# # First version: group norm, per-position displacement and separable 3x3 blur with residual add, in raw Bass with loops on four engines

A Trainium2 kernel in raw Bass, reviewed for correctness before it was run.

## The reference

~~~python
import numpy as np
import jax
import jax.numpy as jnp
def _softmax(x, axis=-1):
    return jax.nn.softmax(x, axis=axis)
def _gelu(x):
    return jax.nn.gelu(x, approximate=True)
def _silu(x):
    return jax.nn.silu(x)
def _sigmoid(x):
    return jax.nn.sigmoid(x)
def _layernorm(x, axis=-1, eps=1e-5):
    m = jnp.mean(x, axis=axis, keepdims=True)
    v = jnp.var(x, axis=axis, keepdims=True)
    return (x - m) / jnp.sqrt(v + eps)
def _scatter_add(tgt, idx, src, axis=0):
    return tgt.at[idx].add(src)
def _segment_sum(src, seg, n):
    return jax.ops.segment_sum(src, seg, n)
kernel_name = 'mk_conv_preact_d1_conv_nchw768_4b3d23'
def setup_inputs(seed: int = 0):
    np.random.seed(seed)
    _w = jnp.asarray
    def _rec_inputs():
        import jax
        import jax.numpy as jnp
        _gk = jax.random.key(seed)
        x = -4.65e-05 + 0.9999 * jax.random.normal(jax.random.fold_in(_gk, 1), (16, 768, 64, 64), jnp.float32)
        return x
    x = _rec_inputs()
    def _L0_conv_setup():
        import jax, jax.numpy as jnp
        from jax import lax
        import numpy as np
        H = W = 64
        SCALE = 64.0
        STRIDE = 16
        CHAN_PER_POS = 16
        KSIZE = 3
        SIGMA = 0.5
        BATCH = 16
        def _init_offset_grid():
            offs = []
            n = 3
            for ih in range(-n, n + 1):
                for iw in range(-n, n + 1):
                    if ih == 0 and iw == 0:
                        continue
                    offs.append([iw * STRIDE / SCALE, ih * STRIDE / SCALE])
            return np.array(offs, dtype=np.float32)
        def _displace(x, offset):
            B, C, h, w = x.shape
            F_off = offset.shape[0]
            bind = C // F_off
            off_px = offset * SCALE
            off_int = lax.stop_gradient(jnp.round(off_px))
            sub = off_px - off_int
            dx = jnp.repeat(off_int[:, 0].astype(jnp.int32), bind)
            dy = jnp.repeat(off_int[:, 1].astype(jnp.int32), bind)
            iy = jnp.arange(h)[None, :] - dy[:, None]
            ix = jnp.arange(w)[None, :] - dx[:, None]
            vy = (iy >= 0) & (iy < h)
            vx = (ix >= 0) & (ix < w)
            iyc = jnp.clip(iy, 0, h - 1)
            ixc = jnp.clip(ix, 0, w - 1)
            ch = jnp.arange(C)
            shifted = x[:, ch[:, None, None], iyc[:, :, None], ixc[:, None, :]]
            mask = (vy[:, :, None] & vx[:, None, :]).astype(x.dtype)
            shifted = shifted * mask[None]
            r = jnp.arange(KSIZE, dtype=x.dtype) - KSIZE // 2
            fx = r[None, :]
            fy = r[:, None]
            kx = fx[None] + sub[:, 0][:, None, None]
            ky = fy[None] + sub[:, 1][:, None, None]
            kern = jnp.exp(-(kx * kx + ky * ky) / (2.0 * SIGMA * SIGMA))
            kern = kern / kern.sum(axis=(1, 2), keepdims=True)
            kern_c = jnp.repeat(kern, bind, axis=0)
            out = lax.conv_general_dilated(shifted, kern_c[:, None, :, :], window_strides=(1, 1), padding='SAME', feature_group_count=C, dimension_numbers=('NCHW', 'OIHW', 'NCHW'))
            return out
        key = jax.random.key(seed)
        k1, k2 = jax.random.split(key)
        C = 48 * CHAN_PER_POS
        x = jax.random.normal(k1, (BATCH, C, H, W), dtype=jnp.float32)
        offset = jnp.asarray(_init_offset_grid()) + 0.01 * jax.random.normal(k2, (48, 2), dtype=jnp.float32)
        return {'x': x, 'offset': offset}
    _L0_conv_all = _L0_conv_setup()
    _L0_conv_in = {k: v for k, v in _L0_conv_all.items() if k in ('offset', )}
    del _L0_conv_all
    return {
        "x": x,
        "L0_conv_offset": _L0_conv_in["offset"],
    }
def reference(x, L0_conv_offset):
    import jax
    import jax.numpy as jnp
    def _L0_conv_ref(x, offset):
        import jax, jax.numpy as jnp
        from jax import lax
        import numpy as np
        H = W = 64
        SCALE = 64.0
        STRIDE = 16
        CHAN_PER_POS = 16
        KSIZE = 3
        SIGMA = 0.5
        BATCH = 16
        def _init_offset_grid():
            offs = []
            n = 3
            for ih in range(-n, n + 1):
                for iw in range(-n, n + 1):
                    if ih == 0 and iw == 0:
                        continue
                    offs.append([iw * STRIDE / SCALE, ih * STRIDE / SCALE])
            return np.array(offs, dtype=np.float32)
        def _displace(x, offset):
            B, C, h, w = x.shape
            F_off = offset.shape[0]
            bind = C // F_off
            off_px = offset * SCALE
            off_int = lax.stop_gradient(jnp.round(off_px))
            sub = off_px - off_int
            dx = jnp.repeat(off_int[:, 0].astype(jnp.int32), bind)
            dy = jnp.repeat(off_int[:, 1].astype(jnp.int32), bind)
            iy = jnp.arange(h)[None, :] - dy[:, None]
            ix = jnp.arange(w)[None, :] - dx[:, None]
            vy = (iy >= 0) & (iy < h)
            vx = (ix >= 0) & (ix < w)
            iyc = jnp.clip(iy, 0, h - 1)
            ixc = jnp.clip(ix, 0, w - 1)
            ch = jnp.arange(C)
            shifted = x[:, ch[:, None, None], iyc[:, :, None], ixc[:, None, :]]
            mask = (vy[:, :, None] & vx[:, None, :]).astype(x.dtype)
            shifted = shifted * mask[None]
            r = jnp.arange(KSIZE, dtype=x.dtype) - KSIZE // 2
            fx = r[None, :]
            fy = r[:, None]
            kx = fx[None] + sub[:, 0][:, None, None]
            ky = fy[None] + sub[:, 1][:, None, None]
            kern = jnp.exp(-(kx * kx + ky * ky) / (2.0 * SIGMA * SIGMA))
            kern = kern / kern.sum(axis=(1, 2), keepdims=True)
            kern_c = jnp.repeat(kern, bind, axis=0)
            out = lax.conv_general_dilated(shifted, kern_c[:, None, :, :], window_strides=(1, 1), padding='SAME', feature_group_count=C, dimension_numbers=('NCHW', 'OIHW', 'NCHW'))
            return out
        return _displace(x, offset)
    def _gn(v, G=32, eps=1e-5):
        B_, C_, H_, W_ = v.shape
        g = v.reshape(B_, G, C_ // G, H_, W_)
        m = jnp.mean(g, axis=(2, 3, 4), keepdims=True)
        s = jnp.var(g, axis=(2, 3, 4), keepdims=True)
        return ((g - m) / jnp.sqrt(s + eps)).reshape(v.shape)
    def _ln_c(v, eps=1e-6):
        m = jnp.mean(v, axis=1, keepdims=True)
        s = jnp.var(v, axis=1, keepdims=True)
        return (v - m) / jnp.sqrt(s + eps)
    def _ln_t(v, eps=1e-5):
        m = jnp.mean(v, axis=-1, keepdims=True)
        s = jnp.var(v, axis=-1, keepdims=True)
        return (v - m) / jnp.sqrt(s + eps)
    def _to_tokens(v):
        B_, C_, H_, W_ = v.shape
        return v.reshape(B_, C_, H_ * W_).transpose(0, 2, 1)
    def _from_tokens(t, like):
        B_, C_, H_, W_ = like.shape
        return t.transpose(0, 2, 1).reshape(B_, C_, H_, W_)
    x = x + _L0_conv_ref(_gn(x), L0_conv_offset)
    return x
_drawn_inputs = setup_inputs
def setup_inputs(seed=0):
    import zlib
    import numpy as np
    out = dict(_drawn_inputs(seed))
    spreads = {}
    factors = {}
    for name, (base, spread) in spreads.items():
        noise = np.random.default_rng([zlib.crc32(name.encode()), seed]).standard_normal(out[name].shape)
        drawn = base * np.exp(spread * noise) if base else spread * noise
        out[name] = jnp.asarray(drawn.astype(out[name].dtype))
    for name, factor in factors.items():
        out[name] = (out[name] * factor).astype(out[name].dtype)
    return out
~~~

## The kernel

A first version; none has passed the check yet.

The kernel computes x plus a displaced, Gaussian-blurred copy of its group-normalised self. It holds nine slots of [16 images x 8 channels, 4096 pixels] in SBUF. TensorE sums over each image's partitions, ScalarE makes mean, squares and deviation and copies x minus mean into a zero-padded frame, and VectorE blurs a shifted window of the frame and adds it in place. Shifts are rounded at run time into a table of window kind, source, target and edge column. The window kind selects one of sixteen static shapes, and the reciprocal deviation is folded into the column weights.

~~~python
import concourse.bass as bass
from concourse import mybir
from contextlib import ExitStack
def build(nc, x, offset, out):
    f32 = mybir.dt.float32
    i32 = mybir.dt.int32
    bf16 = mybir.dt.bfloat16
    ALU = mybir.AluOpType
    ACT = mybir.ActivationFunctionType
    P = 128
    BATCH, CHANNELS, H, W = x.shape
    PIX = H * W
    POSITIONS = offset.shape[0]
    TILE_CH = P // BATCH
    TILES = CHANNELS // TILE_CH
    TILES_PER_POSITION = CHANNELS // POSITIONS // TILE_CH
    GROUPS = 32
    GT = TILES // GROUPS
    GROUP_N = GT * TILE_CH * PIX
    SLOT_GROUPS = 3
    SLOTS = SLOT_GROUPS * GT
    ROUNDS = GROUPS // SLOT_GROUPS
    SCALE = 64.0
    EPS = 1e-5
    BANK = 512
    CHUNKS = PIX // BANK
    SIDES = [H, 52, 36, 20]
    LEAST = [0] + [H + 1 - s for s in SIDES[1:]]
    MOST = [a - 1 for a in LEAST[1:]] + [H]
    PAD = max(m + s - H for m, s in zip(MOST, SIDES))
    LEFT = PAD + 1
    PITCH = W + LEFT
    FRAME_ROWS = PAD + H + PAD + 2
    x_tiles = x.rearrange("b (j c) h w -> j b c (h w)", c=TILE_CH)
    out_tiles = out.rearrange("b (j c) h w -> j b c (h w)", c=TILE_CH)
    ctx = ExitStack()
    with ctx:
        def sb(name, shape, dt=f32):
            return ctx.enter_context(nc.sbuf_tensor(name, shape, dt))
        def pb(name, shape, dt=f32):
            return ctx.enter_context(nc.psum_tensor(name, shape, dt))
        def sem(name):
            return ctx.enter_context(nc.semaphore(name))
        xs = sb("xs", [P, SLOTS * PIX + W])
        frame = sb("frame", [P, FRAME_ROWS * PITCH])
        smooth = sb("smooth", [P, PIX])
        same_image = sb("same_image", [P, P])
        unused = sb("unused", [P, PIX], bf16)
        zeros = sb("zeros", [P, H])
        eps = sb("eps", [P, 1])
        neg_mean = sb("neg_mean", [P, SLOT_GROUPS])
        squares = sb("squares", [P, SLOTS])
        std = sb("std", [P, 1])
        var = sb("var", [P, 1])
        rstd0 = sb("rstd0", [P, 1])
        fix = sb("fix", [P, 2])
        rstd = sb("rstd", [P, 1])
        col_w = sb("col_w", [P, 3])
        side_w = sb("side_w", [P, POSITIONS, 2])
        base_w = sb("base_w", [P, POSITIONS, 3])
        table = sb("table", [P, POSITIONS, 4], i32)
        setup = smooth[:, 0:10 * 2 * POSITIONS].rearrange("p (n f a) -> p n f a", n=10, a=2)
        off = setup[:, 0]
        whole = setup[:, 1]
        rest = setup[:, 2]
        tmp = setup[:, 3]
        norm = setup[:, 4]
        kind = setup[:, 5]
        start = setup[:, 6]
        e = setup[:, 7:10]
        KIND, FROM, TO, EDGE = range(4)
        sum_ps = [pb(f"sum_ps{i}", [P, BANK]) for i in range(SLOT_GROUPS)]
        var_ps = pb("var_ps", [P, BANK])
        frame_v = frame[:, :].rearrange("p (r c) -> p r c", c=PITCH)
        frame_image = frame_v[:, PAD:PAD + H, LEFT:LEFT + W]
        loaded = [sem(f"loaded{s}") for s in range(SLOTS)]
        stored = [sem(f"stored{s}") for s in range(SLOTS)]
        offset_loaded = sem("offset_loaded")
        selector_step = sem("selector_step")
        selector_ready = sem("selector_ready")
        zeros_ready = sem("zeros_ready")
        exp_args_ready = sem("exp_args_ready")
        exps_ready = sem("exps_ready")
        setup_step = sem("setup_step")
        table_ready = sem("table_ready")
        sums_ready = sem("sums_ready")
        mean_ready = sem("mean_ready")
        squares_ready = sem("squares_ready")
        var_ready = sem("var_ready")
        std_ready = sem("std_ready")
        frame_copied = sem("frame_copied")
        frame_ready = sem("frame_ready")
        half_smooth = sem("half_smooth")
        smooth_ready = sem("smooth_ready")
        rstd_step = sem("rstd_step")
        col_w_ready = sem("col_w_ready")
        centre_added = sem("centre_added")
        above_added = sem("above_added")
        tile_done = sem("tile_done")
        block = ctx.enter_context(nc.Block())
        def slot_px(s, a=0, b=PIX):
            return xs[:, s * PIX + a:s * PIX + b]
        @block.sync
        def _(sp):
            sp.dma_start(off[:, :, :], offset.partition_broadcast(P)).then_inc(offset_loaded, 16)
            def load(tile, s):
                sp.dma_start(slot_px(s), x_tiles[tile]).then_inc(loaded[s], 16)
            def store(tile, s):
                sp.wait_ge(tile_done, tile + 1)
                sp.dma_start(out_tiles[tile], slot_px(s)).then_inc(stored[s], 16)
            def round_of(k, refills):
                for s in range(SLOTS):
                    store(k * SLOTS + s, s)
                    if 1 <= s <= refills:
                        sp.wait_ge(stored[s - 1], 16 * (k + 1))
                        load((k + 1) * SLOTS + s - 1, s - 1)
                if refills == SLOTS:
                    sp.wait_ge(stored[SLOTS - 1], 16 * (k + 1))
                    load((k + 1) * SLOTS + SLOTS - 1, SLOTS - 1)
            for s in range(SLOTS):
                load(s, s)
            with sp.Fori(0, ROUNDS - 1) as k:
                round_of(k, SLOTS)
            rest_tiles = TILES - ROUNDS * SLOTS
            round_of(ROUNDS - 1, rest_tiles)
            for s in range(rest_tiles):
                store(ROUNDS * SLOTS + s, s)
            for s in range(SLOTS):
                sp.wait_ge(stored[s], 16 * (ROUNDS + (s < rest_tiles)))
        @block.gpsimd
        def _(pool):
            nc.gpsimd.memset(zeros[:, :], 0.0)
            nc.gpsimd.memset(eps[:, :], EPS)
            nc.gpsimd.memset(frame[:, :], 0.0).then_inc(zeros_ready, 1)
            nc.gpsimd.memset(same_image[:, :], 1.0).then_inc(selector_step, 1)
            v = same_image[:, :].rearrange("p (b c) -> p b c", c=TILE_CH)
            pool.wait_ge(selector_step, 1)
            nc.gpsimd.affine_select(out=v, in_=v, compare_op=ALU.is_ge, fill=0.0, base=0,
                                    pattern=[[-TILE_CH, BATCH], [0, TILE_CH]],
                                    channel_multiplier=1).then_inc(selector_step, 1)
            pool.wait_ge(selector_step, 2)
            nc.gpsimd.affine_select(out=v, in_=v, compare_op=ALU.is_ge, fill=0.0, base=TILE_CH - 1,
                                    pattern=[[TILE_CH, BATCH], [0, TILE_CH]],
                                    channel_multiplier=-1).then_inc(selector_ready, 1)
        @block.tensor
        def _(pe):
            pe.wait_ge(selector_ready, 1)
            def sum_tile(b, i, k):
                s = b * GT + i
                pe.wait_ge(loaded[s], 16 * (k + 1))
                for c in range(CHUNKS):
                    last = nc.tensor.matmul(sum_ps[b][:, :], same_image[:, :],
                                            slot_px(s, c * BANK, (c + 1) * BANK),
                                            start=(i == 0 and c == 0), stop=(i == GT - 1 and c == CHUNKS - 1))
                if i == GT - 1:
                    last.then_inc(sums_ready, 1)
            def sum_squares(group, b):
                pe.wait_ge(squares_ready, GT * (group + 1))
                for i in range(GT):
                    s = b * GT + i
                    last = nc.tensor.matmul(var_ps[:, 0:1], same_image[:, :], squares[:, s:s + 1],
                                            start=(i == 0), stop=(i == GT - 1))
                last.then_inc(var_ready, 1)
            def group_of(k, b, first=False):
                sum_tile(b, 0, k)
                if not first:
                    sum_squares(k * SLOT_GROUPS + b - 1, (b - 1) % SLOT_GROUPS)
                for i in range(1, GT):
                    sum_tile(b, i, k)
            for b in range(SLOT_GROUPS):
                group_of(0, b, first=(b == 0))
            with pe.Fori(1, ROUNDS) as k:
                for b in range(SLOT_GROUPS):
                    group_of(k, b)
            left = GROUPS - ROUNDS * SLOT_GROUPS
            for b in range(left):
                group_of(ROUNDS, b)
            sum_squares(GROUPS - 1, left - 1)
        @block.scalar
        def _(act):
            act.wait_ge(exp_args_ready, 1)
            nc.scalar.activation(e[:, :, :, :], e[:, :, :, :], ACT.Exp, scale=-2.0).then_inc(exps_ready, 1)
            act.wait_ge(zeros_ready, 1)
            act.wait_ge(table_ready, 1)
            def mean(group, b):
                act.wait_ge(sums_ready, group + 1)
                nc.scalar.activation(sum_ps[b][:, :], sum_ps[b][:, :], ACT.Copy, scale=-1.0 / GROUP_N,
                                     accum_out=neg_mean[:, b:b + 1]).then_inc(mean_ready, 1)
            def square(b, i):
                s = b * GT + i
                nc.scalar.activation(unused[:, :], slot_px(s), ACT.Square, bias=neg_mean[:, b:b + 1],
                                     accum_out=squares[:, s:s + 1]).then_inc(squares_ready, 1)
            def fill_frame(group, b, i, first=False):
                tile = group * GT + i
                if not first:
                    act.wait_ge(smooth_ready, tile)
                nc.scalar.activation(frame_image, slot_px(b * GT + i).rearrange("p (r c) -> p r c", c=W),
                                     ACT.Identity, bias=neg_mean[:, b:b + 1]).then_inc(frame_copied, 1)
                position = tile // TILES_PER_POSITION
                edge = act.value_load(table[0:1, bass.ds(position, 1), EDGE:EDGE + 1],
                                      min_val=LEFT - 1, max_val=LEFT + W - 1)
                act.wait_ge(frame_copied, tile + 1)
                nc.scalar.activation(frame_v[:, PAD:PAD + H, bass.ds(edge, 1)],
                                     zeros[:, :].rearrange("p (r c) -> p r c", c=1),
                                     ACT.Copy).then_inc(frame_ready, 1)
            def deviation(group):
                act.wait_ge(var_ready, group + 1)
                nc.scalar.activation(std[:, :], var_ps[:, 0:1], ACT.Sqrt, bias=eps[:, :],
                                     scale=1.0 / GROUP_N).then_inc(std_ready, 1)
            def window(group, b, first=False, last=False):
                nb = (b + 1) % SLOT_GROUPS
                fill_frame(group, b, 0, first)
                deviation(group)
                fill_frame(group, b, 1)
                if not last:
                    mean(group + 1, nb)
                    act.wait_ge(mean_ready, group + 2)
                    square(nb, 0)
                    square(nb, 1)
                fill_frame(group, b, 2)
                if not last:
                    square(nb, 2)
            mean(0, 0)
            act.wait_ge(mean_ready, 1)
            for i in range(GT):
                square(0, i)
            for b in range(SLOT_GROUPS):
                window(b, b, first=(b == 0))
            with act.Fori(1, ROUNDS) as k:
                for b in range(SLOT_GROUPS):
                    window(k * SLOT_GROUPS + b, b)
            for g in range(ROUNDS * SLOT_GROUPS, GROUPS):
                window(g, g % SLOT_GROUPS, last=(g == GROUPS - 1))
        @block.vector
        def _(dve):
            steps = [0]
            def chained(ins):
                steps[0] += 1
                ins.then_inc(setup_step, 1)
                dve.wait_ge(setup_step, steps[0])
            V = nc.vector
            dve.wait_ge(offset_loaded, 16)
            FAR, ROUNDER = 1024.0, 1.5 * 2.0 ** 23
            chained(V.tensor_scalar(off[:, :, :], off[:, :, :], SCALE, FAR, ALU.mult, ALU.min))
            chained(V.tensor_scalar(off[:, :, :], off[:, :, :], -FAR, None, ALU.max))
            chained(V.tensor_scalar(whole[:, :, :], off[:, :, :], ROUNDER, None, ALU.add))
            chained(V.tensor_scalar(whole[:, :, :], whole[:, :, :], ROUNDER, None, ALU.subtract))
            chained(V.tensor_tensor(rest[:, :, :], off[:, :, :], whole[:, :, :], ALU.subtract))
            for k in range(3):
                chained(V.tensor_scalar(tmp[:, :, :], rest[:, :, :], float(k - 1), None, ALU.add))
                last = V.tensor_tensor(e[:, k], tmp[:, :, :], tmp[:, :, :], ALU.mult)
                if k < 2:
                    chained(last)
            last.then_inc(exp_args_ready, 1)
            chained(V.tensor_scalar(whole[:, :, :], whole[:, :, :], float(H), -float(H), ALU.min, ALU.max))
            size_d, below, shrink = tmp, norm, start
            chained(V.scalar_tensor_tensor(size_d[:, :, :], whole[:, :, :], -1.0, whole[:, :, :],
                                           ALU.mult, ALU.max))
            for n, least in enumerate(LEAST[1:]):
                step = float(SIDES[n] - SIDES[n + 1])
                to = kind if n == 0 else below
                chained(V.tensor_scalar(to[:, :, :], size_d[:, :, :], float(least), None, ALU.is_ge))
                if n == 0:
                    chained(V.tensor_scalar(shrink[:, :, :], to[:, :, :], step, None, ALU.mult))
                else:
                    chained(V.tensor_tensor(kind[:, :, :], kind[:, :, :], to[:, :, :], ALU.add))
                    chained(V.scalar_tensor_tensor(shrink[:, :, :], to[:, :, :], step, shrink[:, :, :],
                                                   ALU.mult, ALU.add))
            positive, window, edge = below, size_d, off
            chained(V.tensor_scalar(positive[:, :, :], whole[:, :, :], 0.0, None, ALU.is_gt))
            chained(V.tensor_tensor(start[:, :, :], shrink[:, :, :], positive[:, :, :], ALU.mult))
            chained(V.tensor_tensor(window[:, :, :], start[:, :, :], whole[:, :, :], ALU.subtract))
            chained(V.scalar_tensor_tensor(edge[:, :, :], positive[:, :, :], float(W + 1), whole[:, :, :],
                                           ALU.mult, ALU.subtract))
            chained(V.tensor_scalar(table[:, :, EDGE], edge[:, :, 0], float(LEFT - 1), None, ALU.add))
            chained(V.scalar_tensor_tensor(table[:, :, KIND], kind[:, :, 1], float(len(SIDES)),
                                           kind[:, :, 0], ALU.mult, ALU.add))
            chained(V.scalar_tensor_tensor(table[:, :, TO], start[:, :, 1], float(W), start[:, :, 0],
                                           ALU.mult, ALU.add))
            chained(V.scalar_tensor_tensor(edge[:, :, 1], window[:, :, 1], float(PITCH), window[:, :, 0],
                                           ALU.mult, ALU.add))
            V.tensor_scalar(table[:, :, FROM], edge[:, :, 1], float(PAD * PITCH + LEFT), None,
                            ALU.add).then_inc(table_ready, 1)
            dve.wait_ge(exps_ready, 1)
            chained(V.tensor_tensor(norm[:, :, :], e[:, 0], e[:, 1], ALU.add))
            chained(V.tensor_tensor(norm[:, :, :], norm[:, :, :], e[:, 2], ALU.add))
            chained(V.reciprocal(norm[:, :, :], norm[:, :, :]))
            chained(V.reciprocal(tmp[:, :, 0], e[:, 1, :, 0]))
            chained(V.tensor_tensor(side_w[:, :, 0], e[:, 0, :, 0], tmp[:, :, 0], ALU.mult))
            chained(V.tensor_tensor(side_w[:, :, 1], e[:, 2, :, 0], tmp[:, :, 0], ALU.mult))
            chained(V.tensor_tensor(tmp[:, :, 0], e[:, 1, :, 0], norm[:, :, 0], ALU.mult))
            chained(V.tensor_tensor(tmp[:, :, 0], tmp[:, :, 0], norm[:, :, 1], ALU.mult))
            for k in range(3):
                chained(V.tensor_tensor(base_w[:, :, k], e[:, k, :, 1], tmp[:, :, 0], ALU.mult))
            def reciprocal_std(group):
                dve.wait_ge(std_ready, group + 1)
                V.reciprocal(rstd0[:, :], std[:, :]).then_inc(rstd_step, 1)
                V.tensor_scalar(var[:, :], var_ps[:, 0:1], 1.0 / GROUP_N, EPS, ALU.mult,
                                ALU.add).then_inc(rstd_step, 1)
                dve.wait_ge(rstd_step, 5 * group + 2)
                V.tensor_scalar(fix[:, 0:1], var[:, :], rstd0[:, :], rstd0[:, :], ALU.mult,
                                ALU.mult).then_inc(rstd_step, 1)
                dve.wait_ge(rstd_step, 5 * group + 3)
                V.tensor_scalar(fix[:, 1:2], fix[:, 0:1], -0.5, 1.5, ALU.mult, ALU.add).then_inc(rstd_step, 1)
                dve.wait_ge(rstd_step, 5 * group + 4)
                V.tensor_tensor(rstd[:, :], fix[:, 1:2], rstd0[:, :], ALU.mult).then_inc(rstd_step, 1)
                dve.wait_ge(rstd_step, 5 * group + 5)
            def smooth_tile(rows, cols, group, i, tile, position, src, dst):
                def frame_window(shift):
                    v = frame[:, bass.ds(src + shift, rows * PITCH)]
                    return v.rearrange("p (r c) -> p r c", c=PITCH)[:, :, 0:cols]
                def x_window(a, b):
                    v = xs[:, bass.ds(dst + a * W, (b - a) * W)]
                    return v.rearrange("p (r c) -> p r c", c=W)[:, :, 0:cols]
                sm = smooth[:, 0:rows * cols].rearrange("p (r c) -> p r c", c=cols)
                V.scalar_tensor_tensor(sm, frame_window(-1), side_w[:, bass.ds(position, 1), 0], frame_window(0),
                                       ALU.mult, ALU.add).then_inc(half_smooth, 1)
                dve.wait_ge(half_smooth, tile + 1)
                V.scalar_tensor_tensor(sm, frame_window(1), side_w[:, bass.ds(position, 1), 1], sm,
                                       ALU.mult, ALU.add).then_inc(smooth_ready, 1)
                if i == 0:
                    reciprocal_std(group)
                V.tensor_scalar(col_w[:, :], base_w[:, bass.ds(position, 1), :].rearrange("p a k -> p (a k)"),
                                rstd[:, :], None, ALU.mult).then_inc(col_w_ready, 1)
                dve.wait_ge(smooth_ready, tile + 1)
                dve.wait_ge(col_w_ready, tile + 1)
                V.scalar_tensor_tensor(x_window(0, rows), sm, col_w[:, 1:2], x_window(0, rows),
                                       ALU.mult, ALU.add).then_inc(centre_added, 1)
                dve.wait_ge(centre_added, tile + 1)
                V.scalar_tensor_tensor(x_window(1, rows), sm[:, 0:rows - 1], col_w[:, 0:1], x_window(1, rows),
                                       ALU.mult, ALU.add).then_inc(above_added, 1)
                dve.wait_ge(above_added, tile + 1)
                V.scalar_tensor_tensor(x_window(0, rows - 1), sm[:, 1:rows], col_w[:, 2:3], x_window(0, rows - 1),
                                       ALU.mult, ALU.add).then_inc(tile_done, 1)
            def choose(kind_of, low, high, emit):
                if high - low == 1:
                    emit(low)
                    return
                middle = (low + high) // 2
                with dve.If(kind_of < middle):
                    choose(kind_of, low, middle, emit)
                with dve.Else():
                    choose(kind_of, middle, high, emit)
            with dve.Fori(0, GROUPS) as g:
                base = (g % SLOT_GROUPS) * (GT * PIX)
                for i in range(GT):
                    tile = g * GT + i
                    position = tile // TILES_PER_POSITION
                    def entry(n, top):
                        return dve.value_load(table[0:1, bass.ds(position, 1), n:n + 1], min_val=0, max_val=top)
                    kind_of = entry(KIND, len(SIDES) ** 2 - 1)
                    src = entry(FROM, FRAME_ROWS * PITCH)
                    dst = entry(TO, (H - SIDES[-1]) * (W + 1))
                    dve.wait_ge(frame_ready, tile + 1)
                    def emit(code):
                        ky, kx = divmod(code, len(SIDES))
                        rows, cols = SIDES[ky], SIDES[kx]
                        most = (PAD + MOST[ky]) * PITCH + LEFT + MOST[kx]
                        smooth_tile(rows, cols, g, i, tile, position,
                                    src.with_bounds(min_val=1, max_val=most),
                                    (base + i * PIX + dst).with_bounds(min_val=0, max_val=(SLOTS - 1) * PIX + (H - rows) * W + W - cols))
                    choose(kind_of, 0, len(SIDES) ** 2, emit)
def kernel(x, L0_conv_offset):
    import numpy as np
    import concourse.bacc as bacc
    from concourse.bass_utils import run_bass_kernel_spmd
    nc = bacc.Bacc("TRN2", target_bir_lowering=False, num_devices=1)
    arrays = {"x_dram": np.ascontiguousarray(x), "offset_dram": np.ascontiguousarray(L0_conv_offset)}
    aps = [nc.dram_tensor(name, a.shape, mybir.dt.from_np(a.dtype), kind="ExternalInput").ap()
           for name, a in arrays.items()]
    out = nc.dram_tensor("out_dram", x.shape, mybir.dt.float32, kind="ExternalOutput").ap()
    build(nc, *aps, out)
    r = run_bass_kernel_spmd(nc, [arrays], core_ids=[0])
    return r.results[0]["out_dram"]
~~~

## The check

The check is the build for the chip, then a run in the instruction-level simulator with its race detector on. The run must end, and the outputs must be finite and agree with the reference within bounds. The ways it can end:

A. it passes
B. a data race: two accesses to the same memory (SBUF, PSUM or DRAM) that nothing orders, a PSUM bank conflict among them
C. a semaphore race: a wait that different increments can meet, or an increment or clear that is not ordered with a wait and can change what the wait sees
D. deadlock or hang: instructions wait on each other for ever, whether the build finds the cycle, the simulator stops, or the run times out
E. NaN or inf turns up in an output or on the way
F. wrong values: finite, but they differ from the reference by more than the check allows
G. a read of memory that was never written or still holds another tile's data, or an access out of bounds
H. the build refuses the kernel: no space, an operand or instruction that the hardware rules do not allow, or a check of the builder such as low-precision accumulation
I. the chip stops the program with an error

## The review, before the run

**Space.** `xs` takes 147,712 bytes per partition, `frame` 36,040, `smooth` 16,384, `unused` 8,192 and the rest about 2.6 KB. The total is about 210,900 against about 212,800 usable, which is tight but fits. PSUM uses four full banks.

**Slots.** Load k+1 into a slot follows `sp.wait_ge(stored[s - 1], 16 * (k + 1))`, and the store follows `tile_done`. Each slot has its own `loaded` and `stored` semaphore with one DMA in flight. Rounds 0 to 9 cover tiles 0–89. `round_of(9, 6)` loads tiles 90–95, and the final waits of 176 or 160 match. ACT and DVE never wait on `loaded`, but `sums_ready` carries that order.

**PSUM.** `sum_ps[b]` is rewritten only after a reload, which follows the older group's mean. `var_ps` for group g+1 is written after `square(nb, 2)`. That follows `fill_frame(group, b, 2)`, which waits for `smooth_ready` of 3g+2, so DVE's read in `reciprocal_std(g)` is already done. ACT reads `var_ps` before DVE does, through `std_ready`. No two engines share a bank at once.

**Frame.** ACT refills after `smooth_ready >= tile`, and DVE reads after `frame_ready >= tile + 1`. The edge column is zeroed after a `frame_copied` wait, and the next full copy restores it.

**Counts.** Each tile gives one increment of `half_smooth`, `smooth_ready`, `col_w_ready`, `centre_added`, `above_added` and `tile_done`, whichever of the 16 branches runs. `rstd_step` gets five per group and `squares_ready` three.

**Deadlock.** `mean(g+1)` inside window g needs tile 3(g+1)+2. Its refill is issued at the latest after the store of tile 3(g-1), which belongs to group g-1, so it can finish. PE runs `sum_squares(g)` after the first tile of group g+1, whose slot was freed by group g-2. No cycle was found.

**Indices.** PAD is 20, LEFT 21, PITCH 85 and FRAME_ROWS 106. The smallest source is 1, and shift -1 reaches 0. The largest is 7225, with end 7225+1+1700 = 8926 of 9010. Right overrun reaches at most the next row's 21 pad columns. The edge column is LEFT+|d|-1 for a negative shift and LEFT+64-d for a positive one, which is the tap that must be zero at the image border. Vertical padding holds because only rows inside the window contribute. `x_window` can name up to 44 elements past a slot, inside the extra W, but it touches only `0:cols`.

**Numerics.** The separable weights match: side taps are divided by the centre, and base_w carries e1x and both norms. Rounding with 1.5·2^23 is half-to-even. The Newton step on 1/std is correct. `unused` is bf16, but the squares accumulate into fp32.

**Uninitialised reads.** The pads come from the Pool memset. `zeros` and `eps` precede the memset that raises `zeros_ready`. The last 64 elements of `xs` are never read.

**Doubtful places.**
- Same-engine overwrites without a wait. `square(nb, 0)` and `square(nb, 1)` both write `unused`, and the next tile's first blur writes `smooth` right after the previous tile's last add reads it. One in-order engine keeps such writes behind earlier reads and writes. Every same-engine read-after-write has a wait or a later completed instruction. A detector that demands a semaphore for write-after-write would object here, and the code itself waits on `frame_copied` in such a case.
- Builder acceptance. `side_w[:, bass.ds(position, 1), 0]` is a pointer scalar at a register address. The DMA pairs [128, 4096] with [16, 8, 4096], and `g % SLOT_GROUPS` needs a register modulo.

The least trusted place is the unwaited pair of writes to `unused`, with the register-addressed `side_w` scalar close behind.

Chances: A 0.50, B 0.16, C 0.03, D 0.03, E 0.02, F 0.05, G 0.03, H 0.17, I 0.01.

Forecast: A.

## The result

The version failed with a data race.

~~~text
RaceCondition: Single-core race (core 0)
WRITE(unused) without proper synchronization with prior op WRITE(unused) which is Activation instruction #3, but this WRITE is only synchronized with Activation instructions through #2.
Prior Instruction I-563 : ACT Activation wait:S[mean_ready]>=1 out=[dt.bfloat16@unused_set:[[4096, 128], [1, 4096]], dt.float32@squares_set:[[9, 128], [1, 1]]] in=[dt.float32@xs_set:[[36928, 128], [1, 4096]], dt.float32@neg_mean_set:[[3, 128], [1, 1]], 1, 0] func=ActivationFunctionType.Square  update:S[squares_ready]++1
Current Instruction I-564 : ACT Activation out=[dt.bfloat16@unused_set:[[4096, 128], [1, 4096]], dt.float32@squares_set+1:[[9, 128], [1, 1]]] in=[dt.float32@xs_set+4096:[[36928, 128], [1, 4096]], dt.float32@neg_mean_set:[[3, 128], [1, 1]], 1, 0] func=ActivationFunctionType.Square  update:S[squares_ready]++1
~~~

## The repair

A later version passed the same check. Against the failing version:

~~~diff
--- before.py
+++ after.py
@@ -106,7 +106,7 @@
             def load(tile, s):
                 sp.dma_start(slot_px(s), x_tiles[tile]).then_inc(loaded[s], 16)
             def store(tile, s):
-                sp.wait_ge(tile_done, tile + 1)
+                sp.wait_ge(tile_done, tile + 2)
                 sp.dma_start(out_tiles[tile], slot_px(s)).then_inc(stored[s], 16)
             def round_of(k, refills):
                 for s in range(SLOTS):
@@ -186,8 +186,10 @@
                 act.wait_ge(sums_ready, group + 1)
                 nc.scalar.activation(sum_ps[b][:, :], sum_ps[b][:, :], ACT.Copy, scale=-1.0 / GROUP_N,
                                      accum_out=neg_mean[:, b:b + 1]).then_inc(mean_ready, 1)
-            def square(b, i):
+            def square(group, b, i, first=False):
                 s = b * GT + i
+                if not first:
+                    act.wait_ge(squares_ready, group * GT + i)
                 nc.scalar.activation(unused[:, :], slot_px(s), ACT.Square, bias=neg_mean[:, b:b + 1],
                                      accum_out=squares[:, s:s + 1]).then_inc(squares_ready, 1)
             def fill_frame(group, b, i, first=False):
@@ -215,15 +217,15 @@
                 if not last:
                     mean(group + 1, nb)
                     act.wait_ge(mean_ready, group + 2)
-                    square(nb, 0)
-                    square(nb, 1)
+                    square(group + 1, nb, 0)
+                    square(group + 1, nb, 1)
                 fill_frame(group, b, 2)
                 if not last:
-                    square(nb, 2)
+                    square(group + 1, nb, 2)
             mean(0, 0)
             act.wait_ge(mean_ready, 1)
             for i in range(GT):
-                square(0, i)
+                square(0, 0, i, first=(i == 0))
             for b in range(SLOT_GROUPS):
                 window(b, b, first=(b == 0))
             with act.Fori(1, ROUNDS) as k:
@@ -291,7 +293,8 @@
             chained(V.tensor_tensor(tmp[:, :, 0], e[:, 1, :, 0], norm[:, :, 0], ALU.mult))
             chained(V.tensor_tensor(tmp[:, :, 0], tmp[:, :, 0], norm[:, :, 1], ALU.mult))
             for k in range(3):
-                chained(V.tensor_tensor(base_w[:, :, k], e[:, k, :, 1], tmp[:, :, 0], ALU.mult))
+                last = V.tensor_tensor(base_w[:, :, k], e[:, k, :, 1], tmp[:, :, 0], ALU.mult)
+            last.then_inc(tile_done, 1)
             def reciprocal_std(group):
                 dve.wait_ge(std_ready, group + 1)
                 V.reciprocal(rstd0[:, :], std[:, :]).then_inc(rstd_step, 1)
@@ -312,6 +315,8 @@
                 def x_window(a, b):
                     v = xs[:, bass.ds(dst + a * W, (b - a) * W)]
                     return v.rearrange("p (r c) -> p r c", c=W)[:, :, 0:cols]
+                dve.wait_ge(tile_done, tile + 1)
+                dve.wait_ge(frame_ready, tile + 1)
                 sm = smooth[:, 0:rows * cols].rearrange("p (r c) -> p r c", c=cols)
                 V.scalar_tensor_tensor(sm, frame_window(-1), side_w[:, bass.ds(position, 1), 0], frame_window(0),
                                        ALU.mult, ALU.add).then_inc(half_smooth, 1)
@@ -351,7 +356,6 @@
                     kind_of = entry(KIND, len(SIDES) ** 2 - 1)
                     src = entry(FROM, FRAME_ROWS * PITCH)
                     dst = entry(TO, (H - SIDES[-1]) * (W + 1))
-                    dve.wait_ge(frame_ready, tile + 1)
                     def emit(code):
                         ky, kx = divmod(code, len(SIDES))
                         rows, cols = SIDES[ky], SIDES[kx]
~~~

## Which parts matter

Each of these was run through the same check:

- only the part of the repair at lines 109 to 109 (from `sp.wait_ge(tile_done, tile + 1)`) of the failing version: failed with a data race, as before
- only the part of the repair at lines 294 to 294 (from `chained(V.tensor_tensor(base_w[:, :, k], e[:, k, :, 1], tmp[:, :, 0], `) of the failing version: failed with a data race ("RaceCondition: Single-core race (core 0) / READ(xs) without proper synchronization with prior op WRITE(xs) that updates loaded0 to 16, but this READ only waited on loaded0 >= 0. Both are SDMA packets (numbered per (queue, engine) ring, over the whole run, in the order their producers registered them): prior is packets on HWDGE queue of SP (qSPDynamicHW) engines 0,1,2,3,4,5,6,7,8,9,10,11,12,13,14,15 (#1 on engine 0); current is packets on HWDGE queue of SP (qSPDynamicHW) engines 0,1,2,3,4,5,6,7,8,9,10,11,12,13,14,15 (#10 on engine 0): same ring (engine 0)")
- only the part of the repair at lines 315 to 354 (from `sm = smooth[:, 0:rows * cols].rearrange("p (r c) -> p r c", c=cols)`) of the failing version: failed with a data race, as before
- the repair without its part at lines 109 to 109 (from `sp.wait_ge(tile_done, tile + 1)`) of the failing version: failed with a data race ("RaceCondition: Single-core race (core 0) / READ(xs) without proper synchronization with prior op WRITE(xs) that updates loaded0 to 16, but this READ only waited on loaded0 >= 0. Both are SDMA packets (numbered per (queue, engine) ring, over the whole run, in the order their producers registered them): prior is packets on HWDGE queue of SP (qSPDynamicHW) engines 0,1,2,3,4,5,6,7,8,9,10,11,12,13,14,15 (#1 on engine 0); current is packets on HWDGE queue of SP (qSPDynamicHW) engines 0,1,2,3,4,5,6,7,8,9,10,11,12,13,14,15 (#10 on engine 0): same ring (engine 0)")
- the repair without its part at lines 294 to 294 (from `chained(V.tensor_tensor(base_w[:, :, k], e[:, k, :, 1], tmp[:, :, 0], `) of the failing version: deadlocked ("DeadlockException: Deadlock detected! / simulate(): machine quiescent with 41 timeline(s) still parked — deadlock: /   core 0 I-2743: parked on SemWait { wait: SyncWait { sync_type: semaphore, id: 139, ant_name: Some("tile_done"), wait_mode: sem_ge_reg, wait_value: None, wait_reg: Some("DVE_tmp_2740") }, receive_overhead_ns: 11 }")
- the repair without its part at lines 315 to 354 (from `sm = smooth[:, 0:rows * cols].rearrange("p (r c) -> p r c", c=cols)`) of the failing version: failed with a data race ("RaceCondition: Single-core race (core 0) / WRITE(smooth) without proper synchronization with prior op READ(smooth) which is DVE instruction #41, but this WRITE is only synchronized with DVE instructions through #38. / Prior Instruction I-1321 : DVE TensorTensor out=[dt.float32@base_w_set+2:[[144, 128], [3, 48]]] in=[dt.float32@smooth_set+865:[[4096, 128], [2, 48]], dt.float32@smooth_set+288:[[4096, 128], [2, 48]]] op=AluOpType.mult  update:S[tile_done]++1")

## Why

**The fault.** In the prologue, ScalarE runs `mean(0, 0)`, `act.wait_ge(mean_ready, 1)`, and then `for i in range(GT): square(0, i)`. Every `square` writes the full `unused[:, :]` as its elementwise result; only `accum_out` is wanted. Each one raises `squares_ready`, but no ACT instruction waits on that semaphore. Only PE does, in `sum_squares`.

Counting ACT activations from the start gives #1 the Exp, #2 the Copy in `mean(0, 0)`, #3 `square(0, 0)` and #4 `square(0, 1)`. The wait on `mean_ready` orders what follows after #2. Nothing between #3 and #4 waits for #3, yet both write all 4096 columns of `unused`. That is the message: prior write #3, current write "only synchronized with Activation instructions through #2". The two printed instructions confirm it: their outputs are `squares_set` and `squares_set+1`, and their inputs are `xs_set` and `xs_set+4096`. The detector does not take ScalarE's issue order as ordering these two overlapping writes.

**What removes it.** The edits to `square` and its calls add `act.wait_ge(squares_ready, group * GT + i)`. Before square i of a group, `group * GT + i` is exactly the number of squares issued so far, so the wait is met only when the previous writer of `unused` has completed. The very first square skips it. This gives real ordering rather than hiding the access.

These edits were not run alone. Two runs of other parts without them (line 109, lines 315–354) failed as before. The run of line 294 alone met a different race first. None of the three runs that contain them reports `unused`, and the whole repair passes.

**The other three parts** do not touch `unused`. They form one coupled change for `smooth`.
- In the failing version the last add of a tile reads `sm` and raises `tile_done`. DVE never waits on that before the next tile's first blur overwrites `smooth`. `frame_ready` does not cover it, because ACT refills after `smooth_ready`, which comes before the adds. By the same rule this is a second hazard, hidden behind the first. No run shows this tile-to-tile pair itself.
- The repair adds `dve.wait_ge(tile_done, tile + 1)` before the first blur, raises `tile_done` once from the last `base_w` product, and moves the store's threshold to `tile + 2`.

The runs show the coupling.
- Without line 109, setup's increment satisfies `tile_done >= 1`. The first store then reads `xs` with no wait on `loaded0`. Line 294 alone fails the same way.
- Without line 294, DVE's wait for `tile + 1` comes before the only instruction that raises `tile_done`, the last add of that same tile. For tile 0 it needs 1 and the count is 0, so DVE waits on itself.
- Without lines 315–354, the first blur overwrites `smooth` while #41, the last `base_w` product, which reads setup data there, is unwaited. The repair had dropped `chained` on those three products, so this particular race belongs to that partial version. The failing version chained them.

**Not settled.** The runs do not show whether the `square` edits alone would pass; by the code the `smooth` hazard should be reported next. They do not separate the new `tile_done` wait from the moved `frame_ready` wait, so the need for the move is open. A smaller form, keeping line 294 and the store as they were and adding `dve.wait_ge(tile_done, tile)` before the first blur, was not run.

## On a chip

The reported race should do no harm on a chip: no line reads `unused`, so the order of its two writes cannot reach the output, and each square's `accum_out` goes to its own column. This rests on the code. For the overwrite of `smooth` that lies behind it, nothing shown settles the chip's behaviour: the Trainium skill's VectorE page reports stale same-engine reads after writes, not early overwrites of data still being read.

## The review in hindsight

The review named the cause and the buffer, citing the pair of calls in `window` where the report shows the prologue's pair, then chose another letter. It wrote that "`square(nb, 0)` and `square(nb, 1)` both write `unused`" and called that pair the least trusted place. It gave B only 0.16.

The step that went wrong is "One in-order engine keeps such writes behind earlier reads and writes." The forecast counted on that to satisfy the detector too, although the review added that a detector demanding a semaphore for write-after-write would object. That same sentence held the counter-evidence: the code "itself waits on `frame_copied` in such a case", which is a pure write-after-write on one engine.

The setup code shows the other half: `chained(last)` makes DVE wait for the multiply that reads `tmp` before `tmp` is rewritten, a pure write-after-read. Code that pays for waits in both cases, and omits them for `unused` and `smooth`, should have moved the weight to B. Asking which ACT wait makes `square(nb, 1)` follow the completion of `square(nb, 0)` would have given the answer: none, since no ACT wait stands between the two and only PE waits on `squares_ready`.

The review's `smooth` remark named the hazard that the rest of the repair addresses. Its doubts about builder acceptance were closed by the run, which reached the simulator.

## What to carry to other kernels

In hand-synchronised code, apply the same test to write-after-write and write-after-read on ScalarE or on VectorE as to read-after-write: name the wait or the explicit drain that covers the previous access. A throwaway output that is never read still counts as a write to this race detector, so check that a wait covers the last writer of a shared scratch. When a repair shifts a semaphore's count by an extra increment, move every threshold on it together: here the repair without line 109 raced and the repair without line 294 deadlocked.
